# A change to a kernel

A Trainium2 kernel in raw Bass. Each change is traced through the code before it is run; then its result is given, and at the end why.

## The kernel

This version passes the check below. Parts that the changes do not touch are left out, as marked.

~~~python
from contextlib import ExitStack
import concourse.bass as bass
from concourse import mybir
F32 = mybir.dt.float32
F32R = mybir.dt.float32r
U32 = mybir.dt.uint32
ROW = 516
RSTD_AT, SHIFT_AT, MIX_AT = 512, 513, 514
I32 = mybir.dt.int32
ALU = mybir.AluOpType
ACT = mybir.ActivationFunctionType
AX = mybir.AxisListType
ds = bass.ds
P = 128
CH = 512
EPS = 1e-5
HEADS, DH = 16, 32
HG = P // DH
WIDEST = 30.0
# ... lines 20 to 29 stand in the diff
WO_ITS, WO_LOW_AT, BO_IT = (4, 5, 6, 7), 9, 9
FIRST_HIGH_TILE, FIRST_LOW_AT = 20, 15
AHEAD_TILES = 2
SHIFT_PART = 2
TERMS = ((0, 0), (0, 1), (1, 0))
PIECE_ENDS = (1, 4, 7, 10, 13, 16, 19, 22)
def build_program(nc, x, ctxT, Wq, bq, Wk, bk, Wv, bv, Wo, bo, WeT, be, WrT, br, out):
    L, D = x.shape
    S = ctxT.shape[1]
    KT = D // P
    NG = HEADS // HG
    NC = L // CH
    NSC = -(-S // CH)
    NT = -(-S // P)
    SP_ = NT * P
    LAST = S - (NT - 1) * P
    NE = br.shape[0]
    SCALE = float(DH) ** -0.5
    TPC = CH // P
# ... lines 49 to 52 left out
    v_d = dram("v_scratch", [P, NT, D], F32)
# ... lines 54 to 59 left out
    with ctx:
# ... lines 61 to 64 left out
        psum = ctx.enter_context(nc.psum_tensor("psum", [P, 8, CH], F32))
# ... lines 66 to 69 left out
        q_st = [until_slots.enter_context(nc.sbuf_tensor("q_st0", [P, HG, CH], F32R, side="right"))]
# ... lines 71 to 83 left out
        o_stored = sem("o_stored")
        shared_rows = sb("shared_rows", [P, 4, CH], F32)
        last = last_results(sb, sem, dram, shared_rows, o_d, o_stored)
        q_st.append(until_slots.enter_context(nc.sbuf_tensor("q_st1", [P, HG, CH], F32R, side="right")))
# ... lines 88 to 94 left out
def projections(nc, mem, sb0, sem, psum, ident, ident_ready, unbounded, g):
    L, D, S, KT, NG, NC, NSC, NT, LAST, TPC = (g[n] for n in "L D S KT NG NC NSC NT LAST TPC".split())
    x, ctxT, kh_d, kl_d, v_d, qh_d, ql_d, SCALE = (g[n] for n in "x ctxT kh_d kl_d v_d qh_d ql_d SCALE".split())
    last_w = S - (NSC - 1) * CH
    with mem:
# ... lines 100 to 123 left out
        q_norms = sb("q_norms", [P, NC], F32)
# ... lines 125 to 188 left out
        with nc.Block() as block:
            @block.sync
            def _(sp):
# ... lines 192 to 203 left out
                sp.dma_start(bv_all[:], g["bv"].rearrange("(o n) -> o n", o=1).to_broadcast([P, D])).then_inc(bias_in, 16)
# ... lines 205 to 208 left out
                def store_kv(c, b, w):
# ... lines 210 to 216 left out
                    else:
# ... lines 218 to 220 left out
                        sp.dma_start(v_d[0:LAST, ds(c * TPC + full, 1), :], v_sb[b][0:LAST, full:full + 1, :]).then_inc(v_stored[b], 16)
# ... lines 222 to 251 left out
                for js in (range(half), range(half, NG)):
                    sp.wait_ge(q_hi, (NC - 1) * NG + js.stop)
                    sp.wait_ge(q_lo, (NC - 1) * NG + js.stop)
                    for dst, made in ((qh_d, o_hi), (ql_d, o_lo)):
                        sp.dma_start(dst[:, js.start:js.stop, ds((NC - 1) * CH, CH)],
                                     made[(NC - 1) % 2][:, js.start:js.stop, :].bitcast(F32)).then_inc(q_stored[(NC - 1) % 2], 16)
                sp.wait_ge(q_stored[0], 32)
                load_queries(sp, g, 0, 0, g["q_in"][0])
                for b in range(2):
                    sp.wait_ge(k_stored[b], 32 * ((NSC + 1 - b) // 2))
                    sp.wait_ge(v_stored[b], 16 * ((NSC + 1 - b) // 2 + (1 - b)))
                    sp.wait_ge(q_stored[b], 32 * (NC // 2 + b))
            @block.gpsimd
            def _(pool):
# ... lines 266 to 269 left out
                def square(c, b, w, hi, squared, summed):
                    for j in range(NG):
# ... lines 272 to 275 left out
                        pool.tensor_tensor(squares[:, j, 0:w], h, h, ALU.mult).then_inc(squared, 1)
# ... lines 277 to 291 left out
            def _(act):
# ... lines 293 to 310 left out
                act.activation(w_hi[2][:], w_raw[2][:], ACT.Copy).then_inc(w_hi_ready, 1)
# ... lines 312 to 325 left out
                def x_split(c, b):
                    for k in range(KT):
                        act.wait_ge(x_turned, c * KT + (k + 1))
                        act.activation(a_hi[b][:, k, :], psum[:, k, :], ACT.Copy).then_inc(x_hi, 1)
# ... lines 330 to 351 left out
            def _(dve):
# ... lines 353 to 383 left out
                for j in range(NG):
                    for h in range(HG):
                        dve.memset(of_head[h * DH:(h + 1) * DH, j, HG * j + h:HG * j + h + 1].bitcast(F32), 1.0).then_inc(selector, 1)
# ... lines 387 to 398 left out
                def ln(c, b, i):
                    base = c * LN_STEPS
                    n = [0]
                    def step(ins, wait=True):
                        n[0] += 1
                        ins.then_inc(ln_step, 1)
                        if wait:
                            dve.wait_ge(ln_step, base + n[0])
# ... lines 407 to 422 left out
                    for t in range(TPC):
                        ins = dve.tensor_scalar(xn[b][:, t, :], xn[b][:, t, :], mv[:, t, 0:1], rstd[:, t:t + 1],
                                                ALU.subtract, ALU.mult)
# ... lines 426 to 453 left out
                q_search(NC - 1)
                dve.wait_ge(k_searched, NSC)
                dve.wait_ge(q_searched, NC)
# ... lines 457 to 459 left out
                dve.tensor_tensor(norms[:], k_norm[:], q_norm[:], ALU.mult).then_inc(fold, 1)
# ... lines 461 to 465 left out
                dve.tensor_scalar(too_wide[:], too_wide[:], -1.0, 1.0, ALU.mult, ALU.add).then_inc(fold, 1)
# ... lines 467 to 470 left out
            def _(pe):
                def products(bank, m, n, lhs, rhs):
                    terms = [(k, a, b) for k in range(KT) for a, b in ((0, 0), (0, 1), (1, 0))]
                    for q, (k, a, b) in enumerate(terms):
                        mm = pe.matmul(psum[0:m, bank, 0:n], lhs[a](k), rhs[b](k), start=q == 0, stop=q == len(terms) - 1)
                    return mm
                def sum_squares(c, bank, w, squared, summed):
                    pe.wait_ge(squared, (c + 1) * NG)
                    for j in range(NG):
                        mm = pe.matmul(psum[:, bank, 0:w], of_head[:, j, :], squares[:, j, 0:w], start=j == 0, stop=j == NG - 1)
                    mm.then_inc(summed, 1)
# ... lines 482 to 497 left out
                for k in range(KT):
# ... lines 499 to 505 left out
                    for j in range(NG):
                        terms = ((w_hi, a_hi), (w_hi, a_lo), (w_lo, a_hi))
                        for n, (W, A) in enumerate(terms):
                            mm = pe.matmul(psum[:, j, :], W[0][:, k, j * P:(j + 1) * P], A[0][:, k, :],
                                           start=k == 0 and n == 0, stop=last and n == len(terms) - 1)
                        if last:
                            mm.then_inc(k_mm, 1)
# ... lines 513 to 524 left out
                def turn(c, b):
                    pe.wait_ge(xn_ready, c + 1)
                    pe.wait_ge(x_lo, c * KT)
                    for k in range(KT):
                        if k == Q_SUM_BANK and not (isinstance(c, int) and c < 2):
                            pe.wait_ge(q_searched, c - 1)
                        for t in range(TPC):
                            mm = pe.transpose(psum[:, k, t * P:(t + 1) * P], xn[b][:, t, k * P:(k + 1) * P], ident[:])
                        mm.then_inc(x_turned, 1)
# ... lines 534 to 554 left out
                    q_products(c, b, range(half, NG))
                q_chunks(pe, q_chunk)
                pe.wait_ge(q_searched, NC - 1)
                sum_squares(NC - 1, Q_SUM_BANK, CH, q_squared, q_summed)
# ... lines 559 to 565 stand in the diff
    sums_ready = sem("sums_ready")
    sums_copied = sem("sums_copied")
    bounced = sem("bounced")
    sums_spread = sem("sums_spread")
    inverted = sem("inverted")
    inv_in = sem("inv_in")
    o_left = sem("o_left")
    o_final = sem("o_final")
    return locals()
def load_queries(sp, g, b, it, count):
    for part, src in enumerate((g["qh_d"], g["ql_d"])):
        sp.dma_start(g["q_st"][b][:, part, :].bitcast(F32), src.rearrange("p j l -> p (j l)")[:, ds(it * CH, CH)]).then_inc(count, 16)
def load_shift(sp, g, b, it, count):
    sp.dma_start(g["q_st"][b][0:P:DH, SHIFT_PART, :].bitcast(F32),
# ... lines 580 to 587 left out
def split_attended_high(act, g, i):
# ... lines 589 to 591 left out
    act.activation(attended_parts(g["q_st"], i)[0], attended(g["q_st"], i // 2)[:, :, i % 2, :].bitcast(F32), ACT.Copy).then_inc(g["attended_high"], 1)
# ... lines 593 to 596 left out
def project_rows(pe, psum, g, i, bank):
# ... lines 598 to 603 left out
    for t, (j, A, W) in enumerate(terms):
        mm = pe.matmul(psum[:, bank, :], A[:, j, :], W[:, j, :], start=False, stop=t == len(terms) - 1)
    mm.then_inc(g["wo_mm"], 1)
def store_result(eng, a, j, c):
    place = a["o_d"].rearrange("n (a d) k r -> n d a k r", d=DH)
    b, k = c % 2, c // 2
    for h in range(HG):
        eng.dma_start(place[ds(j * HG + h, 1), :, 2 * b:2 * b + 2, ds(k, 1), :].rearrange("o d a x r -> (o d) a (x r)"),
# ... lines 612 to 618 stand in the diff
    pool.wait_ge(a["inverted"], it + 1)
# ... lines 620 to 626 stand in the diff
def normalise(dve, a, it):
# ... lines 628 to 634 stand in the diff
    NIT = NG * NC
    NT = NT - 1
    REST = HG * LAST
    REST_ROWS = 2 * DH + REST
    STEPS = NT + 1
    FILLS = 7 + HG
    ident = g["ident"]
    O_BANK, LAST_SUM_BANK = ATTENDED_BANK, FIRST_BANK
    results = g["last"]
    TPC = CH // P
    STORES = HG * 16
    with mem:
# ... lines 647 to 651 left out
        v_st = sb("v_st", [P, NT, P], F32)
        ones = sb("ones", [P, DH], F32)
        one_raw = sb("one_raw", [P, D], F32)
        rest_k_raw = sb("rest_k_raw", [P, NG, 2, LAST], F32)
        rest_k = sb("rest_k", [P, NG, 2, 3 * DH], F32R)
        rest_shift = sb("rest_shift", [P, 3 * DH], F32R)
        rest_v = sb("rest_v", [REST_ROWS, NG, P], F32R)
        rest_raw = sb("rest_raw", [REST_ROWS, NG, P], F32)
        rest_probs = sb("rest_probs", [REST_ROWS, CH], F32)
        rest_split = sb("rest_split", [REST_ROWS, CH], F32R)
        probs = sb("probs", [P, P_RING, HG, CH], F32)
# ... lines 663 to 665 left out
        recip, o_sb = (results[n] for n in "recip o_sb".split())
# ... lines 667 to 669 left out
        cuts = [0, *PIECE_ENDS, NT]
        pieces = [(a, b - a) for a, b in zip(cuts, cuts[1:])]
        K_PIECES = len(pieces)
        piece_of = {a: n for n, (a, _) in enumerate(pieces)}
# ... lines 674 to 696 left out
        pv_done = sem("pv_done")
        added = sem("added")
        sums_ready, sums_copied, o_final, o_left = (results[n] for n in "sums_ready sums_copied o_final o_left".split())
        small_in, wo_in, wo_hi_ready, wo_lo_ready, o_stored = (
            g[n] for n in "small_in wo_in wo_hi_ready wo_lo_ready o_stored".split())
        wo_hi, wo_lo, wr, bo_pair, br_all = (g[n] for n in "wo_hi wo_lo wr bo_pair br_all".split())
        bo_high_ready, rest_in = g["bo_high_ready"], g["rest_in"]
        def load_k(sp, j, first, n, count):
            for part, src in enumerate((kh_d, kl_d)):
                sp.dma_start(k_st[:, part:part + 1, first:first + n].bitcast(F32), src[:, ds(j, 1), first:first + n]).then_inc(count, 16)
# ... lines 707 to 720 stand in the diff
            return rests_piled(it) + 16 * i if i else rests_piled(it) - 16 * HG
        summed = [t for t in range(NT) if t not in PILED]
        tile_adds = len(summed) - 2
        adds = tile_adds + 2
        def p_slot(it, t):
            return (it * NT + t) % P_RING
# ... lines 727 to 738 left out
        with nc.Block() as block:
            @block.gpsimd
            def _(pool):
                pool.memset(bo_pair[:, D:].bitcast(F32), 0.0).then_inc(picks_filled, 1)
                pool.wait_ge(picks_filled, 1)
                for r in (0, DH):
                    pool.memset(bo_pair[r:r + 1, D:].bitcast(F32), 1.0).then_inc(picks_filled, 1)
                pool.wait_ge(picks_filled, 3)
# ... lines 747 to 753 stand in the diff
                                       rest_split[DH:DH + REST, :].bitcast(F32), ALU.subtract).then_inc(rest_ready, 1)
                    pool.wait_ge(rest_ready, it + 1)
                def pile_first(it):
                    t = PILED[0]
                    pool.wait_ge(exp_done, it * STEPS + place(t) + 1)
                    if it > 0:
                        pool.wait_ge(added, it * adds)
                    pool.dma_start(out=pile[:], in_=probs[:, p_slot(it, t)]).then_inc(piled, 16)
                    pool.wait_ge(piled, tile_piled(it, 0))
                    for h in range(HG):
                        rows = slice(h * LAST, (h + 1) * LAST)
                        pool.dma_start(out=pile[rows, h, :], in_=rest_probs[rows, :], accum_op=ALU.add).then_inc(piled, 16)
                def pile_up(it, i):
                    t = PILED[i]
                    pool.wait_ge(exp_done, it * STEPS + place(t) + 1)
# ... lines 769 to 783 stand in the diff
                        pool.wait_ge(bo_high_ready, 2)
            @block.sync
            def _(sp):
                def queries(it, b, shifted):
# ... lines 788 to 790 left out
                def keys(j, before, n, shifted):
                    a, m = pieces[n]
                    if before is not None:
                        sp.wait_ge(s_ready, before * STEPS + place(a + m - 1) + 1)
                    sp.wait_ge(k_in[n % 2], 32 * (key_arrivals(j, n, shifted) - 1))
                    load_k(sp, j, a * P, piece_end(n) - a * P, k_in[n % 2])
                def values(j, before, n):
                    a, m = pieces[n]
                    if before is not None:
                        sp.wait_ge(pv_done, before * NT + (a + m))
                    sp.wait_ge(v_in[n % 2], 16 * (arrivals(j, n) - 1))
                    sp.dma_start(v_st[:, a:a + m, :], v_d[:, a:a + m, ds(j * P, P)]).then_inc(v_in[n % 2], 16)
                def result(it):
                    j, c = divmod(it, NC)
                    sp.wait_ge(o_final, it + 1)
                    store_result(sp, results, j, c)
# ... lines 807 to 810 left out
                def step(it, shifted):
                    j, c = divmod(it, NC)
                    reload = c == NC - 1 and j + 1 < NG
                    if reload:
# ... lines 815 to 822 stand in the diff
                            sp.wait_ge(wo_lo_ready, n)
                        if n < NG:
                            sp.dma_start(one_raw[:], g["Wo"][n * P:(n + 1) * P, :]).then_inc(wo_in, 16)
                        else:
                            sp.dma_start(one_raw[:], g["bo"].rearrange("(o n) -> o n", o=1).to_broadcast([P, D])).then_inc(small_in, 16)
                    if FILL_FROM <= it < FILL_FROM + FILL_ITS:
                        fill_table(it - FILL_FROM)
                    if reload:
                        keys(j + 1, it, K_PIECES - 1, shifted)
                    if it + 2 < NIT:
                        sp.wait_ge(s_ready, (it + 1) * STEPS)
                        queries(it + 2, it % 2, shifted)
                    if reload:
                        values(j + 1, it, K_PIECES - 1)
                def weighted(shifted):
# ... lines 838 to 840 left out
                    for n in range(2, K_PIECES):
                        keys(0, None, n, shifted)
                        values(0, None, n)
                        if n == REST_AFTER:
                            sp.wait_ge(filled, FILLS)
                            for o in (0, DH, 2 * DH):
                                for h in range(HG):
                                    sp.dma_start(rest_raw[o + h * LAST:o + (h + 1) * LAST, :, h * DH:(h + 1) * DH],
                                                 v_d[0:LAST, NT, :].rearrange("p (j x) -> p j x", j=NG)[:, :, h * DH:(h + 1) * DH]).then_inc(rest_in, 16)
                    queries(1, 1, shifted)
                    sp.dma_start(wr[:], g["WrT"].rearrange("(k p) e -> p k e", p=P)).then_inc(small_in, 16)
                    sp.dma_start(br_all[:], g["br"].rearrange("(o n) -> o n", o=1).to_broadcast(list(br_all.shape))).then_inc(small_in, 16)
                    for it in range(NIT - 1):
                        step(it, shifted)
                    sp.wait_ge(s_ready, (NIT - 1) * STEPS)
                    load_attended(sp, g, 0)
                    step(NIT - 1, shifted)
                load_k(sp, 0, 0, piece_end(0), first_k_in)
                load_k(sp, 0, piece_end(0), piece_end(1) - piece_end(0), k_in[1])
                sp.dma_start(v_st[:, 0:pieces[0][1], :], v_d[:, 0:pieces[0][1], 0:P]).then_inc(first_v_in, 16)
                values(0, None, 1)
                for part, src in enumerate((kh_d, kl_d)):
                    sp.dma_start(rest_k_raw[:, :, part, :], src[:, :, S - LAST:S]).then_inc(rest_k_in, 16)
                with sp.If(sp.value_load(unbounded[0:1, 0:1], min_val=0, max_val=1) == 1):
# ... lines 865 to 867 left out
                    with sp.Fori(0, NG) as j:
                        sp.wait_ge(ma_mm, j * (NC * TPC * HG * 2))
                        load_k(sp, j, 0, S, ma_k_in)
                        with sp.Fori(0, NC) as c:
                            sp.wait_ge(ma_mm, j * (NC * TPC * HG * 2) + c * (TPC * HG * 2))
                            load_queries(sp, g, 0, j * NC + c, ma_q_in)
                            sp.wait_ge(ma_neg, j * NC + c + 1)
# ... lines 875 to 877 left out
                    sp.wait_ge(ma_stored, NIT * HG * 16)
# ... lines 879 to 884 left out
                sp.wait_ge(s_ready, NIT * STEPS)
                load_attended(sp, g, 1)
                sp.wait_ge(o_stored, (NIT - 1) * STORES)
                sp.wait_ge(g["table_filled"], 32 * FILL_ITS)
            @block.scalar
            def _(act):
                act.preload_act_table(ACT.Exp)
                def fetch(it):
                    act.wait_ge(pv_done, (it + 1) * NT)
                    if it > 1:
                        act.wait_ge(o_stored, (it - 1) * STORES)
# ... lines 896 to 904 stand in the diff
                        act.wait_ge(rest_ready, it)
                        act.wait_ge(piled, rests_piled(it - 1))
                    act.activation(rest_probs[:], psum[0:REST_ROWS, rest_bank(it), :], ACT.Exp, bias=-WIDEST, scale=SCALE).then_inc(exp_done, 1)
                def step(it):
                    for t in range(NT):
                        if t == REST_TILE:
# ... lines 911 to 922 stand in the diff
                            act.wait_ge(rest_in, 16 * 3 * HG)
                            act.activation(rest_v[:], rest_raw[:], ACT.Copy).then_inc(rest_v_stage, 1)
                        if it == BO_IT and t == BO_TILE:
                            act.wait_ge(small_in, 48)
                            act.activation(bo_pair[:, 0:D], one_raw[:], ACT.Copy).then_inc(bo_high_ready, 1)
                        act.wait_ge(s_ready, it * STEPS + place(t) + 1)
                        if it * NT + t >= P_RING:
                            was, u = divmod(it * NT + t - P_RING, NT)
                            act.wait_ge(pv_done, was * NT + u + 1)
                            if u in PILED:
                                act.wait_ge(piled, tile_piled(was, PILED.index(u)))
                            else:
                                act.wait_ge(added, was * adds + add_of(u) + 1)
                        p = p_slot(it, t)
                        act.activation(probs[:, p, 0, :], psum[:, FIRST_BANK, :], ACT.Exp, bias=-WIDEST, scale=SCALE).then_inc(first_done, 1)
                        act.activation(probs[:, p, 1:HG, :], psum[:, bank(it, t, 1):bank(it, t, 1) + HG - 1, :], ACT.Exp, bias=-WIDEST, scale=SCALE).then_inc(exp_done, 1)
                for it in range(NIT):
                    step(it)
                split_attended_high(act, g, 1)
                fetch(NIT - 1)
            @block.vector
            def _(dve):
# ... lines 945 to 952 left out
                for h in range(HG):
                    dve.memset(rest_shift[h * DH:h * DH + 1, :].rearrange("p (o x) -> p o x", x=DH)[:, :, h * LAST:(h + 1) * LAST].bitcast(F32), 1.0).then_inc(filled, 1)
                dve.wait_ge(filled, FILLS)
                with dve.If(dve.value_load(unbounded[0:1, 0:1], min_val=0, max_val=1) == 1):
                    with dve.Fori(0, NIT) as it:
# ... lines 958 to 971 left out
                        dve.tensor_scalar(neg[:], mxx[:], -1.0, None, ALU.mult).then_inc(ma_neg, 1)
                def rest_places(h):
                    return rest_k[h * DH:(h + 1) * DH].rearrange("p j a (o x) -> p (j a) o x", x=DH)[:, :, :, h * LAST:(h + 1) * LAST]
                def build_rest_keys():
                    dve.wait_ge(rest_k_in, 32)
                    for h in range(HG):
                        dve.tensor_copy(rest_places(h), rest_k_raw[h * DH:(h + 1) * DH].rearrange("p j a x -> p (j a) x").unsqueeze(2)
                                        .to_broadcast([DH, NG * 2, 3, LAST])).then_inc(rest_k_built, 1)
                def add(it, k):
                    t = summed[k + 2]
                    into = odd_sums if k % 2 else even_sums[it % 2]
                    dve.wait_ge(exp_done, it * STEPS + place(t) + 1)
# ... lines 984 to 989 left out
                    a = probs[:, p_slot(it, summed[k])] if k < 2 else into[:]
                    nc.vector.tensor_tensor(into[:], a, probs[:, p_slot(it, t)], ALU.add).then_inc(added, 1)
# ... lines 992 to 997 left out
                    nc.vector.tensor_tensor(total[:], total[:], pile[:], ALU.add).then_inc(added, 1)
                def step(it):
                    for k in range(tile_adds):
                        if k == REST_V_AT and it == 0:
# ... lines 1002 to 1012 stand in the diff
                            dve.tensor_tensor(wo_lo[:, n], one_raw[:], wo_hi[:, n].bitcast(F32), ALU.subtract).then_inc(wo_lo_ready, 1)
                        if k == FIRST_LOW_AT and it == NIT - 1:
                            split_attended_low(dve, g, 0)
                    merge(it)
                build_rest_keys()
                for it in range(NIT):
# ... lines 1019 to 1021 left out
            def _(pe):
                def products(it, t, h, term, start, stop):
                    part, of = TERMS[term]
                    rows = slice(h * DH, (h + 1) * DH)
                    return nc.tensor.matmul(psum[:, bank(it, t, h), :], k_st[rows, part, t * P:(t + 1) * P], q_st[it % 2][rows, of, :], start=start, stop=stop)
                def scores(it, t, shifted):
                    if t == 0:
                        pe.wait_ge(q_in[it % 2], queries_in(it, shifted))
                    if it + t == 0:
# ... lines 1031 to 1037 stand in the diff
                    for term in range(len(TERMS)):
                        last = term == len(TERMS) - 1 and not shifted
                        for h in range(HG):
                            mm = products(it, t, h, term, term == 0, last)
                    if shifted:
                        for h in range(HG):
                            row = slice(h * DH, h * DH + 1)
                            mm = nc.tensor.matmul(psum[:, bank(it, t, h), :], shift_ones[row, :], q_st[it % 2][row, SHIFT_PART, :], start=False, stop=True)
                    mm.then_inc(s_ready, 1)
                def rest_scores(it, shifted):
                    b, j = it % 2, it // NC
                    pe.wait_ge(exp_done, it * STEPS + place(REST_TILE - 2) + 1)
# ... lines 1050 to 1052 left out
                    for term, (part, of) in enumerate(TERMS):
                        mm = nc.tensor.matmul(psum[0:REST_ROWS, rest_bank(it), :], rest_k[:, j, part, 0:REST_ROWS], q_st[b][:, of, :],
                                              start=term == 0, stop=term == len(TERMS) - 1 and not shifted)
                    if shifted:
                        mm = nc.tensor.matmul(psum[0:REST_ROWS, rest_bank(it), :], rest_shift[:, 0:REST_ROWS], q_st[b][:, SHIFT_PART, :], start=False, stop=True)
                    mm.then_inc(s_ready, 1)
                def weigh_rest(it):
# ... lines 1060 to 1066 stand in the diff
                    return mm
                def weigh(it, t):
                    if it + t == 0:
                        pe.wait_ge(first_v_in, 16)
                    elif t in piece_of:
                        n = piece_of[t]
                        pe.wait_ge(v_in[n % 2], 16 * arrivals(it // NC, n))
                    pe.wait_ge(exp_done, it * STEPS + place(t) + 1)
# ... lines 1075 to 1082 stand in the diff
                def ahead(it, t, shifted):
                    if t >= NT:
# ... lines 1085 to 1092 stand in the diff
                def step(it, shifted):
                    for t in range(NT):
                        if it == 0 and t == 0:
# ... lines 1096 to 1104 stand in the diff
                            it = j * NC + c
                            pe.wait_ge(ma_k_in, (j + 1) * 32)
                            pe.wait_ge(ma_q_in, (it + 1) * 32)
                            k = 0
                            for t in range(TPC):
                                for h in range(HG):
                                    rows = slice(h * DH, (h + 1) * DH)
                                    for half in range(2):
# ... lines 1113 to 1117 left out
                                        for b in range(4 * half, min(4 * half + 4, -(-S // CH))):
                                            w = min(CH, S - b * CH)
                                            for term, (part, of) in enumerate(TERMS):
                                                mm = pe.matmul(psum[:, b, 0:w], q_st[0][rows, of, t * P:(t + 1) * P],
                                                               k_st[rows, part, b * CH:b * CH + w], start=term == 0, stop=term == len(TERMS) - 1)
                                        mm.then_inc(ma_mm, 1)
                    pe.wait_ge(ma_q_in, (NIT * 2 + 3) * 16)
                    pe.wait_ge(filled, FILLS)
                    for it in range(NIT):
                        step(it, True)
                with pe.Else():
                    for it in range(NIT):
# ... lines 1130 to 1132 left out
                pe.wait_ge(exp_done, NIT * STEPS)
                project_rows(pe, psum, g, 0, 0)
                sum_probs(NIT - 1)
def routed_experts(nc, sb, sem, psum, ident, g):
    L, D, KT, NE = (g[n] for n in "L D KT NE".split())
    NTL = L // P
    K = 2
# ... lines 1140 to 1144 left out
    before = sb("picked_before", [P, NTL + 1, K, NE], F32R)
# ... lines 1146 to 1159 left out
def route_tokens(nc, mem, sb0, sem, psum, ident, g, h):
    D, KT, NG, NE = (g[n] for n in "D KT NG NE".split())
    x, WeT, wr, br_all = (g[n] for n in "x WeT wr br_all".split())
    small_in, results, psum_sums = g["small_in"], g["last"], psum[:, 7, :]
    LAST = (HEADS // HG) * (g["L"] // CH) - 1
    STORES = HG * 16
    NTL, K, table, we_hi, we_lo, picked, before, mix = (h[n] for n in "NTL K table we_hi we_lo picked before mix".split())
# ... lines 1167 to 1169 left out
    NGR = NTL // G4
    TURN = 2
    ROUTE, SHARE, SCALE, CHOOSE, COUNT, EXPS, WEIGHTS = 6, 7, 5, 8, 10, 10, 11
    STEPS = (NGR - 1) * G4 + WEIGHTS + 1
    WO_BANKS, T_BANK, PART_BANK, R_BANK = 4, 4, 6, 7
# ... lines 1175 to 1177 left out
    with mem:
# ... lines 1179 to 1183 left out
        turned_rows = g["shared_rows"]
        parts = sb("parts", [P, G4 * P], F32)
        wr_wide = sb("wr_wide", [P, KT, DH], F32)
# ... lines 1187 to 1231 left out
        with nc.Block() as block:
# ... lines 1233 to 1275 left out
            def _(act):
                def split_high(n):
                    k, e = piece(n)
                    act.wait_ge(we_in[n % RING], 16 * (n // RING + 1))
                    act.activation(we_hi[:, k, e, :], we_raw[n % RING][:], ACT.Copy).then_inc(we_hi_ready, 1)
# ... lines 1281 to 1285 left out
                def copy_turned(i):
# ... lines 1287 to 1290 left out
                    act.activation(turned_rows[:, :, u * P:(u + 1) * P], psum[:, T_BANK + i % 2, :].rearrange("p (k n) -> p k n", k=KT),
                                   ACT.Copy).then_inc(copied, 1)
                def copy_parts(q):
# ... lines 1294 to 1296 left out
                    act.activation(parts[:], psum[:, PART_BANK, :], ACT.Copy).then_inc(parts_copied, 1)
# ... lines 1298 to 1304 left out
                act.wait_ge(results["o_final"], LAST + 1)
                store_result(act, results, HEADS // HG - 1, LAST % (g["L"] // CH))
                for i in range(STEPS):
# ... lines 1308 to 1311 left out
                    if i == TURN:
                        act.wait_ge(results["o_stored"], (LAST + 1) * STORES)
# ... lines 1314 to 1328 left out
            def _(dve):
                n = h["chained"]
                def step(ins):
                    n[0] += 1
                    ins.then_inc(chain, 1)
                    dve.wait_ge(chain, n[0])
# ... lines 1335 to 1353 left out
                def scale(q):
                    dve.wait_ge(rstd_ready, q + 1)
                    step(dve.tensor_tensor(tmp[:], rstd[:], rstd[:], ALU.mult))
                    step(dve.tensor_tensor(tmp[:], tmp[:], var[:], ALU.mult))
                    step(dve.tensor_scalar(tmp[:], tmp[:], -0.5, 1.5, ALU.mult, ALU.add))
                    step(dve.tensor_tensor(rows[q % 2][:, :, RSTD_AT], rstd[:], tmp[:], ALU.mult))
                    dve.scalar_tensor_tensor(out=rows[q % 2][:, :, SHIFT_AT], in0=mv[:, :, 0], scalar=-1.0, in1=rows[q % 2][:, :, RSTD_AT],
                                             op0=ALU.mult, op1=ALU.mult).then_inc(rows_ready, 1)
                def choose(q):
                    r = rows[q % 2]
                    dve.wait_ge(rows_ready, q + 1)
                    step(dve.tensor_tensor(of_shift[:], r[:, :, SHIFT_AT:SHIFT_AT + 1].to_broadcast([P, G4, NE]),
                                           wr_sums[:].unsqueeze(1).to_broadcast([P, G4, NE]), ALU.mult))
                    step(dve.tensor_tensor(of_shift[:], of_shift[:], br_all[:].unsqueeze(1).to_broadcast([P, G4, NE]), ALU.add))
                    dve.wait_ge(routed, 1 + q + 1)
                    step(dve.tensor_tensor(logits[:], psum[:, R_BANK, 0:G4 * NE].rearrange("p (u e) -> p u e", u=G4),
                                           r[:, :, RSTD_AT:RSTD_AT + 1].to_broadcast([P, G4, NE]), ALU.mult))
# ... lines 1371 to 1376 left out
                    dve.tensor_tensor(below[:], top[:], top[:, :, 0:1].to_broadcast([P, G4, 8]), ALU.subtract).then_inc(below_ready, 1)
                def count(q):
# ... lines 1379 to 1384 left out
                    step(dve.tensor_tensor(picked[:, q * G4:(q + 1) * G4], number[:].unsqueeze(1).unsqueeze(1).to_broadcast([P, G4, K, NE]),
                                           at[:].unsqueeze(3).to_broadcast([P, G4, K, NE]), ALU.is_equal))
                    for u in range(q * G4, (q + 1) * G4):
                        step(dve.tensor_tensor(before[:, u + 1], before[:, u].bitcast(F32), picked[:, u].bitcast(F32), ALU.add))
                def weights(q):
                    dve.wait_ge(ex_ready, q + 1)
                    step(dve.tensor_reduce(total[:], below[:], AX.X, ALU.add))
                    step(dve.reciprocal(total[:], total[:]))
                    dve.tensor_tensor(mix[:, q * G4:(q + 1) * G4, :], below[:, :, 0:K], total[:].unsqueeze(2).to_broadcast([P, G4, K]),
                                      ALU.mult).then_inc(mix_ready, 1)
                def beside(i):
# ... lines 1396 to 1400 left out
                    if i == 1:
# ... lines 1402 to 1404 left out
                        step(dve.tensor_scalar(before[:, 0], lane[:, 0:K * NE].rearrange("p (k e) -> p k e", k=K), 0.0, None, ALU.mult))
                    if i == 2:
                        step(dve.tensor_tensor(fold[:], ident[:, 0:NE], ident[:, DH:DH + NE], ALU.add))
                        for k in range(2, KT):
                            ins = dve.tensor_tensor(fold[:], fold[:], ident[:, k * DH:k * DH + NE], ALU.add)
                            if k == KT - 1:
                                ins.then_inc(router_ready, 1)
                            else:
                                step(ins)
                    if i == 3:
                        dve.wait_ge(routed, 1)
# ... lines 1416 to 1425 stand in the diff
                            split_attended_low(dve, g, i + 2)
                        residual(i)
                        beside(i)
                        if i % 2:
# ... lines 1430 to 1441 left out
            def _(pe):
# ... lines 1443 to 1446 left out
                def turn(i):
# ... lines 1448 to 1451 left out
                    for k in range(KT):
                        mm = pe.transpose(psum[:, T_BANK + i % 2, k * P:(k + 1) * P], rows[q % 2][:, u, k * P:(k + 1) * P], ident[:])
                    mm.then_inc(turned, 1)
                def route(q):
# ... lines 1456 to 1460 left out
                    for k in range(KT):
                        mm = pe.matmul(psum[k * DH:(k + 1) * DH, PART_BANK, :], wr_wide[:, k, :], turned_rows[:, k, :], start=True, stop=True)
                    mm.then_inc(parted, 1)
                def share(q):
# ... lines 1465 to 1467 left out
                    for u in range(G4):
                        mm = pe.matmul(psum[:, R_BANK, u * NE:(u + 1) * NE], parts[:, u * P:(u + 1) * P], fold[:], start=True, stop=True)
                    mm.then_inc(routed, 1)
                pe.wait_ge(small_in, 48)
                for i in range(STEPS):
                    if 0 < i < NTL:
                        project(i)
                    if i == 2:
                        pe.wait_ge(router_ready, 2)
                        pe.wait_ge(results["o_final"], LAST + 1)
                        for k in range(KT):
                            mm = pe.matmul(psum[:, R_BANK, 0:NE], all_one, wr[:, k, :], start=k == 0, stop=k == KT - 1)
                        mm.then_inc(routed, 1)
# ... lines 1481 to 1486 left out
def mix_experts(nc, mem, sb0, sem, psum, ident, g, h):
    D, KT, NE, L, out = (g[n] for n in "D KT NE L out".split())
    NTL, K, NS, table, we_hi, we_lo, picked, before, mix = (h[n] for n in "NTL K NS table we_hi we_lo picked before mix".split())
# ... lines 1490 to 1492 left out
    NGR = NTL // G4
# ... lines 1494 to 1497 left out
    RANK_BANK, COUNT_BANK, PLACE_BANK, T_BANK = 0, 1, 2, 4
    OUT_BANKS = (6, 7, 0, 1)
# ... lines 1500 to 1503 left out
    with mem:
# ... lines 1505 to 1527 left out
        rows_flat = g["shared_rows"][:].rearrange("p n c -> p (n c)")
        xs = [rows_flat[:, b * D:(b + 1) * D] for b in range(2)]
        place = xs[0].rearrange("p (i k e) -> p i k e", k=K, e=NE)
# ... lines 1531 to 1556 left out
        with nc.Block(no_gpsimd_drain=True) as block:
            @block.sync
            def _(sp):
                for e in range(NE):
                    sp.dma_start(be_all[:, e, :], g["be"][e:e + 1, :].to_broadcast([P, D])).then_inc(be_in, 16)
# ... lines 1562 to 1614 left out
            def _(act):
# ... lines 1616 to 1622 left out
                def high(s):
# ... lines 1624 to 1626 left out
                    act.activation(x_hi[s % 2], psum[:, T_BANK + s % 2, :].rearrange("p (k n) -> p k n", k=KT), ACT.Copy).then_inc(xh_done, 1)
                act.wait_ge(counted, 4)
                for b in range(HOLD):
                    act.activation(hold[b][:, 0:ROW].rearrange("p (u n) -> p u n", u=G4),
                                   h["lane_wide"][:].unsqueeze(1).to_broadcast([P, G4, P + 1]), ACT.Copy, scale=0.0).then_inc(counted, 1)
# ... lines 1632 to 1641 left out
            def _(dve):
                c = h["chained"]
                def step(ins):
                    c[0] += 1
                    ins.then_inc(chain, 1)
                    dve.wait_ge(chain, c[0])
                def mark_tiles(k, q):
# ... lines 1649 to 1652 left out
                    dve.tensor_tensor(at_tile[m % 2], lane[:, 0:NSE].unsqueeze(1).to_broadcast([P, G4, NSE]),
                                      tile_of[:, us, k:k + 1].to_broadcast([P, G4, NSE]), ALU.is_equal).then_inc(marked, 1)
# ... lines 1655 to 1660 left out
                def index(k):
# ... lines 1662 to 1667 left out
                    dve.tensor_scalar(near[k][:], row_of[:], 2.0, None, ALU.mult).then_inc(indexed, 1)
# ... lines 1669 to 1746 left out
            def _(pe):
# ... lines 1748 to 1754 left out
                def turn(s):
# ... lines 1756 to 1758 left out
                    for k in range(KT):
                        mm = pe.transpose(psum[:, T_BANK + s % 2, k * P:(k + 1) * P], xs[s % 2][:, k * P:(k + 1) * P], ident[:])
# ... lines 1761 to 1764 left out
                def multiply(s, e):
# ... lines 1766 to 1770 left out
                    for t, (k, A, W) in enumerate(terms):
                        mm = pe.matmul(psum[:, OUT_BANKS[s % 4], :], A[s % 2][:, k, :], W[:, k, ds(e, 1), :].rearrange("p o n -> p (o n)"),
# ... lines 1773 to 1815 left out
~~~

## The check

Each version is built for the chip and then run in the instruction-level simulator with its race detector on. The run must end, and the outputs must be finite and agree with the reference within bounds. A version can fail by a data race, a semaphore race, a deadlock, NaN or inf, wrong values, a read of memory that it has not written, or a refusal by the build. The simulator fills memory that was never written with NaN and refuses most reads of bytes that still belong to an earlier tile. The race detector takes semaphore waits and drains, with what follows from them, as order. Queue order serves between TensorE's matmuls and transposes, except in the row-tile case below; on another engine it does not order a compute instruction's write after an earlier compute instruction's read, whatever the distance. It also counts as data races, when nothing orders them, two engines on one PSUM bank and 32-partition quadrant, reads included; two matmuls from different row tiles of one tiling mode into one bank and quadrant; and two Pool instructions in which different Q7 cores both read or both write the same 16 partitions, the cores being counted from each operand's start partition. A wait on an engine's compute instruction covers its earlier compute instructions. Most reads of SBUF or PSUM bytes last written under another tensor's name are refused, padding included.

## Change 1, to the kernel above

~~~diff
--- before.py
+++ after.py
@@ -20,10 +20,10 @@
 SLACK = 1.02
 P_RING = 9
 FIRST_BANK, SETS, ATTENDED_BANK = 7, (0, 3), 6
-REST_TILE, SUM_TILE = 2, 5
+REST_TILE, CATCH_UP_TILES = 2, (12, 5)
 PILED = (4, 9, 14, 19)
-REST_V_AT, REST_AT = 13, 21
-INVERT_AT, NORMALISE_AT = 7, 12
+REST_V_AT = 13
+INVERT_AT, NORMALISE_AT, LATE_INVERT_AT, LATE_NORMALISE_AT = 7, 12, 14, 18
 REST_AFTER = 5
 FILL_FROM, FILL_ITS = 9, 8
 REST_V_TILE, BO_TILE = 16, 8
@@ -559,7 +559,7 @@
                 pe.wait_ge(fold, 3)
                 pe.transpose(psum[0:1, K_SUM_BANK, 0:P], norms[:], ident[:]).then_inc(norms_turned, 1)
 def last_results(sb, sem, dram, shared_rows, o_d, o_stored):
-    recip, o_sb = shared_rows[:, 0, :], [shared_rows[:, 1 + b, :] for b in range(2)]
+    recip, o_sb = [shared_rows[:, 3 * b, :] for b in range(2)], [shared_rows[:, 1 + b, :] for b in range(2)]
     spread = sb("spread", [P, CH // DH], F32)
     spread_inv = sb("spread_inv", [P, CH // DH], F32)
     sum_d, inv_d = (dram(name, [HG, CH], F32) for name in ("sum_scratch", "inv_scratch"))
@@ -612,7 +612,7 @@
                       a["o_sb"][c % 2][h * DH:(h + 1) * DH, :].rearrange("p (a r) -> p a r", a=2)).then_inc(a["o_stored"], 16)
 def spread_sums(pool, a, it):
     pool.wait_ge(a["sums_copied"], it + 1)
-    pool.dma_start(a["sum_d"], a["recip"][0:P:DH, :]).then_inc(a["bounced"], 16)
+    pool.dma_start(a["sum_d"], a["recip"][it % 2][0:P:DH, :]).then_inc(a["bounced"], 16)
     pool.wait_ge(a["bounced"], it * 32 + 16)
     pool.dma_start(a["spread"][:], a["sum_d"].rearrange("h (p f) -> (h p) f", p=DH)).then_inc(a["sums_spread"], 16)
 def broadcast_inverses(pool, a, it):
@@ -620,7 +620,7 @@
     pool.dma_start(a["inv_d"].rearrange("h (p f) -> (h p) f", p=DH), a["spread_inv"][:]).then_inc(a["bounced"], 16)
     pool.wait_ge(a["bounced"], it * 32 + 32)
     for h in range(HG):
-        pool.dma_start(a["recip"][h * DH:(h + 1) * DH, :], a["inv_d"][h:h + 1, :].to_broadcast([DH, CH])).then_inc(a["inv_in"], 16)
+        pool.dma_start(a["recip"][it % 2][h * DH:(h + 1) * DH, :], a["inv_d"][h:h + 1, :].to_broadcast([DH, CH])).then_inc(a["inv_in"], 16)
 def invert_sums(dve, a, it):
     dve.wait_ge(a["sums_spread"], it * 16 + 16)
     dve.reciprocal(a["spread_inv"][:], a["spread"][:]).then_inc(a["inverted"], 1)
@@ -628,7 +628,7 @@
     dve.wait_ge(a["inv_in"], it * (16 * HG) + 16 * HG)
     dve.wait_ge(a["o_left"], it + 1)
     o = a["o_sb"][it % 2]
-    dve.tensor_tensor(o, o, a["recip"], ALU.mult).then_inc(a["o_final"], 1)
+    dve.tensor_tensor(o, o, a["recip"][it % 2], ALU.mult).then_inc(a["o_final"], 1)
 def attention(nc, mem, sb0, sem, psum, unbounded, g):
     S, SP_, NG, NC, NT, LAST, SCALE, D, L = (g[n] for n in "S SP_ NG NC NT LAST SCALE D L".split())
     kh_d, kl_d, v_d, qh_d, ql_d, shift_d = (g[n] for n in "kh_d kl_d v_d qh_d ql_d shift_d".split())
@@ -707,14 +707,22 @@
         assert LAST == 2
         def place(t):
             return t + (t >= REST_TILE)
+        catch_up = {NIT - 2: CATCH_UP_TILES[0], NIT - 1: CATCH_UP_TILES[1]}
+        assert REST_TILE < min(CATCH_UP_TILES)
+        def summed_in(it):
+            return ([it - 2] if 2 <= it < NIT - 1 else []) + ([it - 1] if it in catch_up else [])
         def fills_before(it, t):
-            return it * (STEPS + 1) + place(t) + (t >= SUM_TILE)
+            return it * STEPS + (it == NIT - 1) + place(t) + (it in catch_up and t >= catch_up[it])
         def bank(it, t, h):
             return SETS[fills_before(it, t) % 2] + h - 1 if h else FIRST_BANK
         def rest_bank(it):
             return SETS[(fills_before(it, REST_TILE) - 1) % 2]
         def sum_bank(it):
-            return SETS[(fills_before(it + 1, SUM_TILE) - 1) % 2] if it + 1 < NIT else LAST_SUM_BANK
+            if it == NIT - 1:
+                return LAST_SUM_BANK
+            if it + 1 in catch_up:
+                return SETS[(fills_before(it + 1, catch_up[it + 1]) - 1) % 2]
+            return rest_bank(it + 2) + 1
         def rests_piled(it):
             return 16 * (it * (len(PILED) + HG) + 1 + HG)
         def tile_piled(it, i):
@@ -747,7 +755,7 @@
                 def split_rest(it):
                     pool.wait_ge(exp_done, it * STEPS + REST_TILE + 1)
                     if it > 0:
-                        pool.wait_ge(pv_done, (it - 1) * NT + REST_AT + 1)
+                        pool.wait_ge(pv_done, it * NT)
                     pool.tensor_copy(rest_split[:], rest_probs[:]).then_inc(rest_high, 1)
                     pool.wait_ge(rest_high, it + 1)
                     pool.tensor_tensor(rest_split[DH:DH + REST, :], rest_probs[DH:DH + REST, :],
@@ -769,15 +777,20 @@
                     pool.wait_ge(piled, tile_piled(it, i - 1) if i > 1 else rests_piled(it))
                     pool.dma_start(out=pile[:], in_=probs[:, p_slot(it, t)], accum_op=ALU.add).then_inc(piled, 16)
                 for it in range(NIT):
+                    finishing = summed_in(it)
                     split_rest(it)
                     pile_first(it)
-                    if it > 0:
-                        spread_sums(pool, results, it - 1)
+                    for n in finishing[:1]:
+                        spread_sums(pool, results, n)
                     pile_up(it, 1)
-                    if it > 0:
-                        broadcast_inverses(pool, results, it - 1)
+                    for n in finishing[:1]:
+                        broadcast_inverses(pool, results, n)
                     pile_up(it, 2)
+                    for n in finishing[1:]:
+                        spread_sums(pool, results, n)
                     pile_up(it, 3)
+                    for n in finishing[1:]:
+                        broadcast_inverses(pool, results, n)
                     if it == BO_IT:
                         pool.wait_ge(bo_high_ready, 1)
                         pool.tensor_tensor(bo_pair[DH:2 * DH, 0:D], one_raw[DH:2 * DH, :], bo_pair[DH:2 * DH, 0:D].bitcast(F32), ALU.subtract).then_inc(bo_high_ready, 1)
@@ -815,8 +828,8 @@
                         for n in range(K_PIECES - 1):
                             keys(j + 1, it, n, shifted)
                             values(j + 1, it, n)
-                    if it > 0:
-                        result(it - 1)
+                    for n in summed_in(it):
+                        result(n)
                     if WO_ITS[0] - 1 <= it <= WO_ITS[-1]:
                         n = it - WO_ITS[0] + 1
                         if n > 0:
@@ -896,9 +909,9 @@
                     act.activation(o_sb[it % 2], psum[:, O_BANK, :], ACT.Copy).then_inc(o_left, 1)
                 def copy_sums(it):
                     act.wait_ge(sums_ready, it + 1)
-                    if it > 0:
-                        act.wait_ge(o_final, it)
-                    act.activation(recip, psum[:, sum_bank(it), :], ACT.Copy).then_inc(sums_copied, 1)
+                    if it > 1:
+                        act.wait_ge(o_final, it - 1)
+                    act.activation(recip[it % 2], psum[:, sum_bank(it), :], ACT.Copy).then_inc(sums_copied, 1)
                 def rest(it):
                     act.wait_ge(s_ready, it * STEPS + REST_TILE + 1)
                     if it > 0:
@@ -911,12 +924,14 @@
                             if it > 0:
                                 fetch(it - 1)
                             rest(it)
-                        if t == SUM_TILE and it > 0:
-                            copy_sums(it - 1)
                             if it in WO_ITS:
                                 n = WO_ITS.index(it)
                                 act.wait_ge(wo_in, 16 * (n + 1))
                                 act.activation(wo_hi[:, n], one_raw[:], ACT.Copy).then_inc(wo_hi_ready, 1)
+                            if it - 2 in summed_in(it):
+                                copy_sums(it - 2)
+                        if t == catch_up.get(it):
+                            copy_sums(it - 1)
                         if t == FIRST_HIGH_TILE and it == NIT - 1:
                             split_attended_high(act, g, 0)
                         if it == 0 and t == REST_V_TILE:
@@ -1002,11 +1017,11 @@
                             dve.wait_ge(rest_v_stage, 1)
                             dve.tensor_tensor(rest_v[2 * DH:], rest_raw[2 * DH:], rest_v[2 * DH:].bitcast(F32), ALU.subtract).then_inc(rest_v_stage, 1)
                         add(it, k)
-                        if it > 0:
-                            if k == INVERT_AT:
-                                invert_sums(dve, results, it - 1)
-                            if k == NORMALISE_AT:
-                                normalise(dve, results, it - 1)
+                        for late, n in enumerate(summed_in(it)):
+                            if k == (LATE_INVERT_AT if late else INVERT_AT):
+                                invert_sums(dve, results, n)
+                            if k == (LATE_NORMALISE_AT if late else NORMALISE_AT):
+                                normalise(dve, results, n)
                         if k == WO_LOW_AT and it in WO_ITS:
                             n = WO_ITS.index(it)
                             dve.wait_ge(wo_hi_ready, n + 1)
@@ -1031,7 +1046,7 @@
                         pe.wait_ge(first_k_in, 32 * (1 + shifted))
                     elif t in piece_of:
                         pe.wait_ge(k_in[piece_of[t] % 2], 32 * key_arrivals(it // NC, piece_of[t], shifted))
-                    if t in (REST_TILE, SUM_TILE):
+                    if t in (REST_TILE, catch_up.get(it)):
                         pe.wait_ge(exp_done, it * STEPS + place(t - 1) + 1)
                     elif it * NT + t >= 1:
                         pe.wait_ge(first_done, it * NT + t)
@@ -1060,7 +1075,7 @@
                     pe.wait_ge(rest_ready, it + 1)
                     if it == 0:
                         pe.wait_ge(rest_v_stage, 2)
-                    nc.tensor.matmul(psum[:, O_BANK, :], rest_v[:, it // NC, :], rest_split[:], start=False, stop=False)
+                    nc.tensor.matmul(psum[:, O_BANK, :], rest_v[:, it // NC, :], rest_split[:], start=False, stop=True).then_inc(pv_done, 1)
                 def over_keys(bank, lhs, rhs, start, stop):
                     for h in range(HG):
                         mm = nc.tensor.matmul(psum[h * DH:(h + 1) * DH, bank, :], lhs(h), rhs(h), start=start, stop=stop)
@@ -1075,8 +1090,9 @@
                     if t == 0:
                         pe.wait_ge(o_left, it)
                     p = p_slot(it, t)
-                    over_keys(O_BANK, lambda h: v_st[:, t, h * DH:(h + 1) * DH], lambda h: probs[:, p, h, :], t == 0,
-                              t == NT - 1).then_inc(pv_done, 1)
+                    mm = over_keys(O_BANK, lambda h: v_st[:, t, h * DH:(h + 1) * DH], lambda h: probs[:, p, h, :], t == 0, False)
+                    if t < NT - 1:
+                        mm.then_inc(pv_done, 1)
                 def sum_probs(it):
                     pe.wait_ge(added, (it + 1) * adds)
                     over_keys(sum_bank(it), lambda h: ones[:], lambda h: even_sums[it % 2][:, h, :], True, True).then_inc(sums_ready, 1)
@@ -1085,8 +1101,12 @@
                         it, t = it + 1, t - NT
                     if it < NIT:
                         if t == REST_TILE:
+                            if it > 0:
+                                weigh_rest(it - 1)
                             rest_scores(it, shifted)
-                        if t == SUM_TILE and it > 0:
+                            if it - 2 in summed_in(it):
+                                sum_probs(it - 2)
+                        if t == catch_up.get(it):
                             pe.wait_ge(exp_done, it * STEPS + place(t - 2) + 1)
                             sum_probs(it - 1)
                         scores(it, t, shifted)
@@ -1096,9 +1116,9 @@
                             for u in range(AHEAD_TILES):
                                 ahead(0, u, shifted)
                         ahead(it, t + AHEAD_TILES, shifted)
-                        if t == REST_AT:
-                            weigh_rest(it)
                         weigh(it, t)
+                    if it == NIT - 1:
+                        weigh_rest(it)
                 with pe.If(pe.value_load(unbounded[0:1, 0:1], min_val=0, max_val=1) == 1):
                     with pe.Fori(0, NG) as j:
                         with pe.Fori(0, NC) as c:
@@ -1416,10 +1436,10 @@
                         step(dve.tensor_copy(wr_sums[:], psum[:, R_BANK, 0:NE]))
                 split_attended_low(dve, g, 2)
                 dve.wait_ge(results["sums_ready"], LAST + 1)
-                step(dve.reciprocal(results["recip"], psum_sums))
+                step(dve.reciprocal(results["recip"][LAST % 2], psum_sums))
                 dve.wait_ge(results["o_left"], LAST + 1)
                 o = results["o_sb"][LAST % 2]
-                dve.tensor_tensor(o, o, results["recip"], ALU.mult).then_inc(results["o_final"], 1)
+                dve.tensor_tensor(o, o, results["recip"][LAST % 2], ALU.mult).then_inc(results["o_final"], 1)
                 for i in range(STEPS):
                     if i < NTL:
                         if 0 < i < NTL - 2:
~~~

### Trace

1. Diff in order.
- Constants: `SUM_TILE` and `REST_AT` go; `CATCH_UP_TILES` (12, 5), `LATE_INVERT_AT` 14 and `LATE_NORMALISE_AT` 18 come.
- `last_results`, `spread_sums`, `broadcast_inverses`, `normalise`: `recip` becomes rows 0 and 3 of `shared_rows`, indexed by `it % 2`.
- `summed_in`, `fills_before`, `sum_bank`: new sum schedule and PSUM banks.
- Pool: `split_rest` waits `pv_done >= it * NT`; finishing calls follow `summed_in`.
- SP: `result(n)` for `summed_in(it)`.
- ACT: `copy_sums` waits `o_final` one lower; the Wo split moves to `REST_TILE`.
- DVE: invert and normalise at early or late places.
- PE: `weigh_rest` goes last, carries `stop=True` and the NT-th `pv_done`; `sum_probs` moves.
- Router: `recip[LAST % 2]`.

2. Is each iteration summed once? `summed_in(it)` gives it-2 for it = 2..NIT-2, so 0..NIT-4. It also gives NIT-3 at NIT-2 and NIT-2 at NIT-1; NIT-1 stays with the router. PE (`it - 2 in summed_in(it)`, then `catch_up`), ACT, Pool, DVE and SP walk the same order. Counts such as `it * 32 + 16` remain sequential.

3. Banks. Each ordinary iteration makes STEPS = NT+1 fills. NIT-2 gets one more at tile 12, and `(it == NIT - 1)` carries it on: NIT-2 ends at fill (NIT-2)*STEPS+NT+1 and NIT-1 starts at (NIT-1)*STEPS+1, which is the next one. Parity is continuous.

4. Does the ordinary sum collide in PSUM? Suppose tile 0 used set A (banks 0-2); then tile 1 uses B, rest A, tile 2 B. `sum_bank(it-2)` is `rest_bank(it) + 1`, bank 1, beside rest's bank 0. `rest_scores` waits `exp_done` through tile 0, so the readers of A are finished. Tile 2 waits `exp_done` through tile 1. Tile 3 goes to A and waits `first_done` of tile 2; ACT runs `rest(it)` and `copy_sums(it-2)` before that activation, so both reads are covered. No overlap remains.

5. The catch-up sum at NIT-2, tile 12, takes tile 10's set after `place(10)+1`. Tile 12 takes tile 11's set after `exp_done` of tile 11. Tile 13 returns to the sum's set behind `first_done` of tile 12, which follows `copy_sums`. Tile 5 of NIT-1 has the same shape.

6. Can DVE overwrite `even_sums[it % 2]` before PE reads it for it-2? The first write in iteration it is `add(it, 0)`, with t = `summed[2]` = 2, and it waits `exp_done` through tile 2. That activation waits tile 2's `s_ready`, issued on PE after `sum_probs(it-2)`; ACT has also passed `sums_ready` in `copy_sums`. The read is ordered first. For NIT-3 the buffer is rewritten only in NIT-1, which is later still.

7. `recip[n % 2]`: `copy_sums(n)` writes all 128 partitions after `o_final >= n-1`, that is after `normalise(n-2)`, the last reader of that row. The DMA out of it was waited through `bounced`, and the broadcasts through `inv_in`. For n = 0 and 1 there is no earlier user. Row 3 has a full write before its first read.

8. `sum_d`, `spread`, `spread_inv` and `inv_d` remain single. At NIT-2 the order on DVE is invert NIT-4 at k=7, normalise at 12, invert NIT-3 at 14, normalise at 18. Pool starts the second spread after waiting `inverted` and `bounced` for the first, and writes `inv_d` after the second inversion, which follows the first `inv_in` wait. All four are ordered.

9. Is k=18 reached? `tile_adds` is NT-6, so NT must be at least 25; NT=24 would omit `normalise(NIT-3)` and hang SP. S is not printed. `PIECE_ENDS` goes in threes from 1 to 22, which suggests a last piece 22..25 and NT=25; then k=18 is the last add, on tile 24. This rests on an unprinted shape and remains a risk.

10. Does late finishing deadlock at NIT-2? `copy_sums(NIT-3)` is at tile 12; Pool spreads after piling tile 14; DVE inverts after tile 20's add; Pool broadcasts after piling tile 19; DVE normalises after tile 24. No wait points back to later work.

11. `pv_done`. Tiles 0..NT-2 give one each and `weigh_rest` gives the NT-th. `weigh_rest(it-1)` sits in `ahead(it, 2)`, after `weigh(it-1, NT-1)` and before `weigh(it, 0)`. TensorE matmuls complete in program order, as the Trainium skill states, so the NT-th increment covers tile NT-1. Waits for earlier tiles keep their numbers. The last iteration calls it after the loop, so `fetch(NIT-1)` gets NIT*NT.

12. Cycle around `weigh_rest`? It needs `rest_ready` from the previous iteration's Pool work, and Pool needs the `weigh_rest` before that. ACT's `fetch(it-1)` at tile 2 needs scores of tiles 0 and 1, already issued, that `weigh_rest`, and the stores through it-3. On a reload, SP's last `values` waits for it after `queries(it+2)`; tiles 0 and 1 of the new keys were loaded earlier. No cycle.

13. Accumulation: tile 0 starts the group in all four quadrants of bank 6, and `weigh_rest` adds across all 128 partitions with `start=False`. Per the Trainium skill the bits stay set, so the late addition accumulates; `rest_split` is rewritten only after `pv_done >= it * NT`.

14. `o_sb`: `fetch(it-1)` in step it waits stores through it-3; `result(it-3)` ran in step it-1. The row of it-2 has the other parity and awaits normalising. Do two result sets in flight confuse `o_stored`? Ordinary steps now issue `result(it-2)` after the fetch that covered it-3. At NIT-2 sets NIT-4 and NIT-3 may both be in flight while `fetch(NIT-2)` waits for NIT-4. The earlier schedule had adjacent sets in flight at every such wait, and it passed; both sets are issued on SP. Lines 807-810 are left out. This is not shown to be new.

15. Attended loads: `load_attended(sp, g, 0)` follows step NIT-2, which still issues results through NIT-3, and the second follows NIT-2's result. The data sets are unchanged.

16. Wo move: for n=0, SP issues `one_raw` in step 3 and ACT waits in step 4 at tile 2. SP's step-3 wait before that load, `o_final` 2, needs nothing from ACT after that point. For later n, `wo_lo_ready` comes from the preceding step's k=9. It closes.

17. Router: NIT is 4*NC, so LAST is odd and row 3 is used. `turned_rows` is written only after `o_stored` reaches (LAST+1)*STORES, which follows `o_final`. Row 3 is then free.

18. The riskiest new access is the `even_sums` read two iterations late, closed by `dve.wait_ge(exp_done, it * STEPS + place(t) + 1)`. The remaining doubts are NT and the `o_stored` sharing. No certain fault appears, so a pass is forecast.

Verdict before the run: it passes the check (chance of passing: 82 in 100).

### Result

The version failed with a semaphore race.

~~~text
SemaphoreRace: SP (I-4557) increments semaphore 159:o_stored from 1856 to 1872 and is not ordered after Activation (I-8755)'s wait for it >= 1856, which can be met by SP (I-4552) (incremented it to 1808), SP (I-4553) (incremented it to 1824), SP (I-4554) (incremented it to 1840), SP (I-4555) (incremented it to 1856) and also by SP (I-4553) (incremented it to 1824), SP (I-4554) (incremented it to 1840), SP (I-4555) (incremented it to 1856) and this update: on hardware the wait may pass after either.
~~~

## Trying a fix

With STORES = 64, 1856 is 29 * 64: the Activation wait is `fetch(30)`, which counts results 0 to 28. SP I-4552 to I-4555 are the four stores of result 28, and I-4557 is the first of result 29. So NIT is 32. `for n in summed_in(it):` followed by `result(n)` issues both sets in SP step 30, and ACT waits only in step 31. `o_final` orders normalising, not completion of earlier stores, so an increment of result 29 can replace one of result 28. Formerly result 28 preceded `queries(31, ...)`, whose arrival likely ordered it; step 14 dismissed this difference. A repair must order result 29 after completion of result 28. A wait in `result` does this without making `fetch` wait for more; it guards every adjacent pair.

~~~diff
--- before.py
+++ after.py
@@ -817,4 +817,6 @@
                     j, c = divmod(it, NC)
                     sp.wait_ge(o_final, it + 1)
+                    if it > 0:
+                        sp.wait_ge(o_stored, it * STORES)
                     store_result(sp, results, j, c)
                 def fill_table(i):
~~~

SP now issues I-4557's store only after all of result 28 has landed, so its increment is ordered after those that ACT's wait counts. The new wait needs only stores issued earlier by SP, so it adds no cycle, and later increments follow it on SP. No memory or count changes. The remaining risk is a second fault hidden by this one, in the late catch-up steps or the attended loads; the printed orders there appear closed. Chance of passing: 86 in 100.

The patched version passed the check.

The pass confirms that the added `o_stored` wait closes the reported race; the patched version was not run on a chip. In ordinary steps the wait adds no order: `result(it - 2)` follows `o_final`, and so `fetch(it - 1)`, which has already waited for the results through it-3. It adds order before result 29, which the message asks for, and before result 30, which no message reported. "A repair must order result 29 after completion of result 28" is too strict: making the wait in `fetch(30)` count result 29 too would also remove the race. "step 14 dismissed this difference" is false: the step never mentions `queries`. Its protection by `queries(31, ...)` rests partly on left-out lines, as "likely" says.

## Why change 1 failed

The rule, from the DMA page of the Trainium skill: DMAs in flight on one semaphore can fill each other's count. In ordinary steps `copy_sums(it - 2)` follows `fetch(it - 1)` on ACT, so the next result's increments come after the wait. The catch-up sum lacks that order. By the skill page a chip can be harmed: `fetch(30)` may overwrite `o_sb[0]` while a store still reads it.

The trace in hindsight. Step 14 reached the place and closed it wrongly. It noted that "NIT-4 and NIT-3 may both be in flight while `fetch(NIT-2)` waits for NIT-4", then relied on "The earlier schedule had adjacent sets in flight at every such wait, and it passed; both sets are issued on SP". A pass of other code is no order, and issue on one queue is not completion order.

Printed lines decide it: `for n in summed_in(it):` has no `o_stored` wait between its two results. Step 14 did note the order of ordinary steps, "after the fetch that covered it-3", but did not ask for the same order at the catch-up.

Step 9's doubt is settled by the message: SP issued a store of result 29, so `o_final` reached 30 and k=18 was reached. The pass of the patched version agrees. Step 18 left the `o_stored` doubt open yet still forecast a pass.

To carry over. When a change lets two groups of DMAs be in flight on one semaphore, from one queue or several, check that each wait for the first group's total is ordered before the second group's increments, or that the first group's completion is waited for before the second is issued, or that the waiting engine is already ordered after the first group's completion in another way.
